# A change to a kernel

A Trainium2 kernel in raw Bass. Each change is traced through the code before it is run; then its result is given, and at the end why.

## The inputs

From the reference program:

~~~python
kernel_name = 'mk_gnn_preln_d2_gnn_r64_84ae25'
~~~

The reference program's inputs, by name, type and shape:

~~~text
x: float32 [50000, 128]
src: int32 [12500]
dst: int32 [12500]
edge_type_16: int32 [12500]
edge_type_5: int32 [12500]
L0_gnn_Ws: float32 [5, 128, 128]
L0_gnn_bs: float32 [5, 128]
L1_gnn_weight1: float32 [8, 128, 128]
L1_gnn_comp1: float32 [16, 8]
L1_gnn_root1: float32 [128, 128]
L1_gnn_bias1: float32 [128]
L1_gnn_ln1_g: float32 [128]
L1_gnn_ln1_b: float32 [128]
L1_gnn_weight2: float32 [8, 128, 128]
L1_gnn_comp2: float32 [16, 8]
L1_gnn_root2: float32 [128, 128]
L1_gnn_bias2: float32 [128]
L1_gnn_ln2_g: float32 [128]
L1_gnn_ln2_b: float32 [128]
~~~

## The kernel

This version passes the check below. Parts that the changes do not touch are left out, as marked.

~~~python
from contextlib import ExitStack
import concourse.bass as bass
from concourse import mybir
ALU = mybir.AluOpType
ACT = mybir.ActivationFunctionType
AX = mybir.AxisListType
F32 = mybir.dt.float32
BF16 = mybir.dt.bfloat16
I32 = mybir.dt.int32
N = 50000
E = 12500
D = 128
R1 = 16
B1 = 8
HEAD = 32
P = 125
TG = 4
NT = E // P
NG = NT // TG
GE = TG * P
NI = N // GE
BLK = 4
EPS = 1e-5
SLOPE = 0.1
# ... lines 25 to 31 stand in the diff
    with ctx:
        def sb(name, shape, dt=F32):
            return ctx.enter_context(nc.sbuf_tensor(name, shape, dt))
        def sem(name):
            return ctx.enter_context(nc.semaphore(name))
        def dram(name, shape, dt=F32):
            return nc.dram_tensor(name, shape, dt).ap()
        tab1 = dram("tab1", [2 * E, D])
        tab2 = dram("tab2", [2 * E, D])
        node_row = dram("node_row", [N, 1], I32)
        x1_dram = dram("x1_dram", [E, D])
        own1_dram = dram("own1_dram", [D, E])
        own2_dram = dram("own2_dram", [D, E])
        ident = sb("ident", [128, 128])
        identb = sb("identb", [128, 128], BF16)
        no_row = sb("no_row", [P, N // P], I32)
        anti = sb("anti", [128, 128])
        anti_t = sb("anti_t", [NT, NT])
        sel = sb("sel", [48, R1, 128], BF16)
        ones = sb("ones", [128, 128])
        onesb = sb("onesb", [128, 128], BF16)
        relno = sb("relno", [128, 1])
        runs = sb("runs", [128, 1])
        slotno = sb("slotno", [P, NT])
        blockno = sb("blockno", [128, 1])
        epst = sb("epst", [128, 1])
        wt = sb("wt", [128, 2, 9, 128])
        wsum = sb("wsum", [128, 18])
        w0t = sb("w0t", [128, 4 * HEAD])
        b0t = sb("b0t", [128, 1])
        ln = sb("ln", [128, 4])
        brow = sb("brow", [128, 2, 128])
        bcol = sb("bcol", [128, 2])
        bsum = sb("bsum", [128, 2])
# ... lines 66 to 75 stand in the diff
        found = sb("found", [P, NT])
        nowrow = sb("nowrow", [P, 2, 2 * TG], I32)
        nowsrc = sb("nowsrc", [P, 2, TG], I32)
        rowsrc = sb("rowsrc", [P, 2, TG], I32)
        hit = sb("hit", [P, NT])
        slotf = sb("slotf", [P, NT])
        dstb = sb("dstb", [128, 2, GE + 1], I32)
        et5b = sb("et5b", [128, 2, GE], I32)
        scaled = sb("scaled", [128, NS, GE])
        contc, hotc, runc, prodc = (scaled[:, m, :] for m in range(4))
        carryc = sb("carryc", [128, 1])
        flip = sb("flip", [NT, P])
        cnt_all = sb("cnt_all", [P, NT, 2 + BLK + R1])
        cnt_f = sb("cnt_f", [P, NT])
        cnt_b = sb("cnt_b", [P, NT])
        rdeg = sb("rdeg", [P, NT, BLK])
        coef = sb("coef", [P, NT, R1])
        coef3 = sb("coef3", [P, NT, 48], BF16)
        coef3g = sb("coef3g", [P, TG, 48], BF16)
        coeft = sb("coeft", [48, E], BF16)
        cont = sb("cont", [128, E], BF16)
        xin = sb("xin", [P, NX, TG, D])
        outr = sb("outr", [P, 2, TG, D])
        nd, nd1, nd2 = sb("nd", [P, TG, D]), sb("nd1", [P, TG, D]), sb("nd2", [P, TG, D])
        fd, fd1, fd2 = sb("fd", [128, GE]), sb("fd1", [128, GE]), sb("fd2", [128, GE])
        zd, zd2 = sb("zd", [128, GE]), sb("zd2", [128, GE])
        sq_d = sb("sq_d", [P, TG, D], BF16)
        sq_d2 = sb("sq_d2", [P, TG, D], BF16)
        st_d = sb("st_d", [P, TG, 6])
        mv_d, mv_d1, mv_d2 = sb("mv_d", [P, TG, 6]), sb("mv_d1", [P, TG, 6]), sb("mv_d2", [P, TG, 6])
        gat = sb("gat", [P, 2, 2 * TG, D])
        nowidx = sb("nowidx", [P, 2, 2 * TG], I32)
        nowout = sb("nowout", [P, TG], I32)
        ne = sb("ne", [P, TG, D])
        fe = sb("fe", [128, 2, GE])
        te = sb("te", [128, GE])
        ye = sb("ye", [P, TG, D])
        mask = sb("mask", [128, GE])
        msg = sb("msg", [128, GE])
        total = msg
        agg = sb("agg", [128, 2, GE])
        mean = sb("mean", [P, TG, D])
        carry = sb("carry", [128, 3])
        x1e = sb("x1e", [P, TG, D])
        x1b = sb("x1b", [P, 2, TG, D])
        ne2 = sb("ne2", [P, TG, D])
        own = sb("own", [128, 2, GE])
        te2 = sb("te2", [128, GE])
        fo = sb("fo", [128, GE])
        sq_e = sb("sq_e", [P, TG, D], BF16)
        st_e = sb("st_e", [P, TG, 6])
        st_t = sb("st_t", [P, TG, 6])
        mv_s = sb("mv_s", [P, TG, 6])
        mv_y = sb("mv_y", [P, TG, 6])
        mv_t = sb("mv_t", [P, TG, 6])
        bank = [ctx.enter_context(nc.psum_tensor(f"bank{i}", [128, 512], F32)) for i in range(8)]
        D1, D2, D3, E1, E2, E3 = bank[0:6]
# ... lines 133 to 144 stand in the diff
        coef_now, coef_turned, coef_ready = sem("coef_now"), sem("coef_turned"), sem("coef_ready")
# ... lines 146 to 152 stand in the diff
        d_sq, d_sd1, d_rs1, d_yn = sem("d_sq"), sem("d_sd1"), sem("d_rs1"), sem("d_yn")
        d_ynT, d_t, d_z = sem("d_ynT"), sem("d_t"), sem("d_z")
        d_y2, d_sq2, d_sd2, d_rs2, d_yn2 = (sem("d_y2"), sem("d_sq2"), sem("d_sd2"), sem("d_rs2"), sem("d_yn2"))
        d_yn2T, d_t2, d_z2, d_back, d_out = sem("d_yn2T"), sem("d_t2"), sem("d_z2"), sem("d_back"), sem("d_out")
        d_st = [sem("d_st0"), sem("d_st1")]
        now_ready = sem("now_ready")
        g_s = [sem("g_s0"), sem("g_s1")]
        g_d = [sem("g_d0"), sem("g_d1")]
        ld_e = [sem("ld_e0"), sem("ld_e1")]
        ld_x1 = [sem("ld_x10"), sem("ld_x11")]
        s_var, s_sd, s_rs = sem("s_var"), sem("s_sd"), sem("s_rs")
        s_norm = [sem("s_norm0"), sem("s_norm1")]
        t_x1 = [sem("t_x10"), sem("t_x11")]
        s_hT, s_h, s_m0, s_y = sem("s_hT"), sem("s_h"), sem("s_m0"), sem("s_y")
        s_sq, s_sd1, s_rs1, s_yn = sem("s_sq"), sem("s_sd1"), sem("s_rs1"), sem("s_yn")
        cont_ready, msg_ready, agg_ready, agg_T, carried, t_mean = (
            sem("cont_ready"), sem("msg_ready"), sem("agg_ready"), sem("agg_T"), sem("carried"), sem("t_mean"))
# ... lines 170 to 175 left out
        m_own, m_sum = sem("m_own"), sem("m_sum")
# ... lines 177 to 198 left out
                    c = m + first % 4
                    body(f * 4 + c, f * 2 + c // 2, c % 2, (f, c))
            for i in range(NG - tail, NG):
                at(i)
        def is_last(i):
            return type(i) is int and i == NG - 1
        def reuse(eng, s, n):
            if type(n) is not int or n > 0:
                eng.wait_ge(s, n)
        def counted(eng, reg):
            eng.reg_add(reg, reg, 1)
            return eng.snap(reg)
        def column(ap, i):
# ... lines 212 to 219 stand in the diff
            (h, a), (f, c) = half, four
            return (n, h + a // 2 if a > 1 else h, a % 2, f + c // NX if c >= NX else f, c % NX)
        def item_no(n):
            return item_at(n, (n // 2, n % 2), (n // NX, n % NX))
        def steps_p(i, k, q, four):
            f, c = four
            return [tuple(item_at(i + d, (k, q + d), (f, c + d)) for d in range(3))]
        def steps_a(i, k, q):
            items = [item_at(i * 2 + (NG + d), (i, NG + d), (k, 2 * q + NG + d)) for d in range(4)]
            return [items[0:3], items[1:4]]
        def steps_b(i, k, q, four):
            f, c = four
            left = NG - 1 - i if type(i) is int else 2
# ... lines 233 to 240 left out
        turn_bank = [E1, D1]
# ... lines 242 to 247 left out
            return [(kind, j, sub) for j in range(n)]
        def steps_in(text):
            return [(x[0], int(x[1:].rstrip("'")), int(x[-1] == "'")) for x in text.split()]
        ORDER_P = steps_in("C0 X0 Z0 X1 C1 Z1 C2 Y0 Z2 C3 X2 Y1 Y2 Z3 X3 Z4 Z5 Y3 Y4 X4 X5 C4 Z6 Y5 X6")
        ORDER_A = steps_in("G0 E0 Z0 X0 Y0 L0 X1 E1 Z1 Z2 Y1 X2 Y2 Z3 G1 Y3 Z4 X3 E2 Y4 E3 Z5 X4 G2 "
                           "I0 X5 Z6 Y5 X6 I1 G3 E4 Z0' Z1' L5 Z2' Y0' E5 X0' L6 G4 Z3' E6 X1' Y1' G5 X2' "
                           "Z4' X3' Y2' G6 Y3' Z5' X4' L7 E7 G7 Y4' E8 X5' Y5' Z6' X6'")
        ORDER_B = steps_in("X0 Z0 N0 N1 X1 Z1 U0 U1 M0 Y0 M1 Z2 U2 M2 M3 U3 Y1 M4 U4 M5 M6 I0 M7 Y2 X2 M8 Z3 X3 "
                           "U5 Y3 Z4 Y4 X4 M9 U6 M10 X5 Z5 U7 Y5 M11 Z6 X6")
        ORDER_C = steps_in("M0 M1 U0 U1 M2 M3 U2 U3 M4 U4 M5 M6 U5 M7 U6 U7 M8 U8 N0 N1 M9 U9 N2 M10 M11")
        THIRD = dict(Z=0, Y=1, X=2)
        START = stream("X", 7, 0) + merged(stream("Y", 6), stream("X", 7, 1))
        BARE = 6
# ... lines 261 to 269 stand in the diff
                n, _, par, _, r = item
                sp.wait_ge(d_out, n + 1)
                if type(n) is not int or n + NX < NI:
                    load_x(n + NX, r)
                sp.dma_start(dense_rows(out, n), outr[:, par, :, :]).then_inc(d_st[par], 16)
            for r in range(NX):
                load_x(r, r)
            for l, (root, v) in enumerate(((root1, v1), (root2, v2))):
                sp.dma_start(wt[:, l, 0, :], root).then_inc(ld_w, 16)
                sp.dma_start(wt[:, l, 1:9, :], v.rearrange("b i o -> i b o")).then_inc(ld_w, 16)
            for l, (b, g, be, comp) in enumerate(((bias1, g1, be1, comp1), (bias2, g2, be2, comp2))):
                sp.dma_start(brow[:, l, :], b.partition_broadcast(128)).then_inc(ld_w, 16)
                sp.dma_start(bcol[:, l:l + 1], b.unsqueeze(1)).then_inc(ld_w, 16)
                sp.dma_start(ln[:, 2 * l:2 * l + 1], g.unsqueeze(1)).then_inc(ld_w, 16)
                sp.dma_start(ln[:, 2 * l + 1:2 * l + 2], be.unsqueeze(1)).then_inc(ld_w, 16)
                sp.wait_ge(dve_const, 1)
                sp.dma_start(take[96:96 + R1, 2 + BLK + l * B1:2 + BLK + (l + 1) * B1], comp).then_inc(ld_w, 16)
            sp.dma_start(w0t[:, :].rearrange("i (r o) -> i r o", r=4),
                         w0[0:4, :, 0:HEAD].rearrange("r i o -> i r o")).then_inc(ld_w, 16)
            for r in range(4):
                sp.dma_start(b0t[r * HEAD:(r + 1) * HEAD, :], b0[r, 0:HEAD].unsqueeze(1)).then_inc(ld_w, 16)
            def load_count(i, q):
                for h, p0 in ((0, 0), (1, 32), (0, 64)):
                    sp.dma_start(dstb[p0:p0 + 32, q, :],
                                 dst_both[h, bass.ds(i * GE, GE + 1)].partition_broadcast(32)).then_inc(ld_cnt[q], 16)
                for h, p0 in ((0, 0), (1, 32), (0, 96)):
                    sp.dma_start(et5b[p0:p0 + 32, q, :],
                                 et_both[h, bass.ds(i * GE, GE)].partition_broadcast(32)).then_inc(ld_cnt[q], 16)
                sp.dma_start(et5b[64:96, q, :], et5[bass.ds(i * GE, GE)].partition_broadcast(32)).then_inc(ld_cnt[q], 16)
            sp.wait_ge(pool_const, 1)
# ... lines 300 to 309 left out
            def load_edges(i, q):
                sp.dma_start(dstb[:, q, :], dst_ext[bass.ds(i * GE, GE + 1)].partition_broadcast(128)).then_inc(ld_e[q], 16)
                sp.dma_start(et5b[:, q, :], et5[bass.ds(i * GE, GE)].partition_broadcast(128)).then_inc(ld_e[q], 16)
# ... lines 313 to 315 left out
            def store_sources(i, k, q):
                sp.wait_ge(s_norm[q], k + 1)
                sp.dma_start(rows_of(tab1, E, i), ne[:, :, :]).then_inc(st_ns, 16)
            store_sources(0, 0, 0)
            def pass_a(i, k, q):
# ... lines 321 to 326 left out
                sp.dma_start(rows_of(tab2, E, i), ye[:, :, :]).then_inc(st_zs, 16)
# ... lines 328 to 366 left out
                    reuse(sp, st_out, 16 * TG * i)
                    load_x1(i + 1, 1 - q)
            each_group(sp, pass_c)
        @block.gpsimd
        def _(pool):
            pool_reg = pool.alloc_register("pool_reg")
            pool.reg_mov(pool_reg, 0)
            out_reg = pool.alloc_register("out_reg")
            pool.reg_mov(out_reg, 0)
            row_reg = pool.alloc_register("row_reg")
            pool.reg_mov(row_reg, 0)
            used_reg = [pool.alloc_register("used0"), pool.alloc_register("used1")]
            for reg in used_reg:
# ... lines 380 to 393 stand in the diff
            nc.gpsimd.affine_select(out=anti_t[:, :], in_=anti_t[:, :], compare_op=ALU.not_equal, fill=1.0,
                                    base=-(NT - 1), pattern=[[1, NT]], channel_multiplier=1)
            nc.gpsimd.affine_select(out=anti[:, :], in_=anti[:, :], compare_op=ALU.not_equal, fill=1.0,
                                    base=-(P - 1), pattern=[[1, 128]], channel_multiplier=1).then_inc(pool_const, 1)
            for m in range(3):
                if m:
                    pool.wait_ge(pool_const, m + 1)
                nc.gpsimd.affine_select(out=sel[:, :, :], in_=sel[:, :, :], compare_op=ALU.not_equal, fill=1.0,
                                        base=-R1 * m, pattern=[[-1, R1], [0, 128]], channel_multiplier=1
                                        ).then_inc(pool_const, 1)
            pool.wait_ge(pool_const, 4)
            nc.gpsimd.affine_select(out=take[:, 2:2 + BLK], in_=take[:, 2:2 + BLK], compare_op=ALU.not_equal,
                                    fill=1.0, base=-64, pattern=[[-1, BLK]], channel_multiplier=1
                                    ).then_inc(pool_const, 1)
            def gather_x(i, k, q, j0):
                for j in range(j0, j0 + TG):
                    pool.indirect_dma_start(
                        out=gat[:, q, j, :], out_offset=None, in_=x,
                        in_offset=bass.IndirectOffsetOnAxis(ap=nowidx[:, q, j:j + 1], axis=0),
                    ).then_inc((g_s if j < TG else g_d)[q], 16)
            def next_indices(ap, i, q, n):
                nc.gpsimd.tensor_copy(nowidx[:, q, 0:n], column(ap, i)).then_inc(now_ready, 1)
# ... lines 416 to 422 stand in the diff
                again = type(k) is not int or k > 0
                used = counted(pool, used_reg[q]) if again else 0
                pool.wait_ge(idx_split, 1)
                if again:
                    pool.wait_ge(s_norm[q], used)
                pool.wait_ge(now_ready, copied)
                gather_x(i, k, q, 0)
            def gather_dests(i, k, q):
                again = type(k) is not int or k > 0
                used = pool.snap(used_reg[q]) if again else 0
                pool.wait_ge(idx_split, 1)
                if again:
                    pool.wait_ge(t_x1[q], used)
                gather_x(i, k, q, TG)
# ... lines 437 to 443 stand in the diff
                pool.wait_ge(tab_cleared, 16)
                pool.wait_ge(row_now, copied)
                for j in range(TG):
                    pool.indirect_dma_start(
                        out=node_row, out_offset=bass.IndirectOffsetOnAxis(ap=nowrow[:, q, j:j + 1], axis=0),
                        in_=nowrow[:, q, TG + j:TG + j + 1], in_offset=None, bounds_check=N - 1, oob_is_err=False,
                    ).then_inc(row_stored, 16)
# ... lines 451 to 457 stand in the diff
                pool.wait_ge(idx_split, 1)
                pool.wait_ge(src_now, copied)
                for j in range(TG):
                    pool.indirect_dma_start(
                        out=rowsrc[:, q, j:j + 1], out_offset=None, in_=node_row,
                        in_offset=bass.IndirectOffsetOnAxis(ap=nowsrc[:, q, j:j + 1], axis=0),
                    ).then_inc(looked[q], 16)
            def save_found(i, k, q):
                pool.wait_ge(looked[q], (k + 1) * 64)
                nc.gpsimd.tensor_copy(found[:, bass.ds(i * TG, TG)], rowsrc[:, q, :]).then_inc(found_now, 1)
            next_sources(0, 0, 0)
            gather_sources(0, 0, 0)
            gather_dests(0, 0, 0)
# ... lines 471 to 500 left out
            def gather_m(tab, i, k, q, l):
                reuse(pool, m_gT[q], k + (uses(q) if l else 0))
                pool.wait_ge(slots_ready, 1)
                next_indices(sidx, i, q, TG)
                copied = counted(pool, pool_reg)
                pool.wait_ge(idx_split, 1)
                pool.wait_ge(now_ready, copied)
                for j in range(TG):
                    pool.indirect_dma_start(
                        out=gat[:, q, j, :], out_offset=None, in_=tab,
                        in_offset=bass.IndirectOffsetOnAxis(ap=nowidx[:, q, j:j + 1], axis=0),
# ... lines 512 to 525 left out
            def scatter(i, q):
                reuse(pool, st_out, 16 * TG * i)
                done = counted(pool, out_reg)
                pool.wait_ge(slots_ready, 1)
                nc.gpsimd.tensor_copy(nowout[:, :], column(tidx, i)[:, 0:TG]).then_inc(out_now, 1)
                pool.wait_ge(slots_ready, 1)
                pool.wait_ge(out_now, done)
                pool.wait_ge(m_out, done)
                for j in range(TG):
                    pool.indirect_dma_start(
                        out=out, out_offset=bass.IndirectOffsetOnAxis(ap=nowout[:, j:j + 1], axis=0),
# ... lines 537 to 549 left out
        def _(act):
# ... lines 551 to 555 left out
            def squares(b, sq, mv, ready, n, summed, done):
                act.wait_ge(ready, n)
                for j in range(TG):
                    t = nc.scalar.activation(sq[:, j, :], b[0:P, j * D:(j + 1) * D], ACT.Square,
                                             accum_out=mv[:, j, SUM:SUM + 1])
                t.then_inc(summed, 1)
                root_of(mv, SUM, 1.0 / D, summed, n, done)
# ... lines 563 to 596 left out
            act.wait_ge(pool_const, 5)
            for n_, x_ in enumerate(START):
                if n_ == BARE:
                    act.wait_ge(ld_w, 16 * 19)
# ... lines 601 to 606 left out
            def edges(j, group):
# ... lines 608 to 616 left out
                elif j == 5:
                    bring(fe[:, 0, :], E1[:, 0:GE], s_hT, n, s_h, ACT.Relu)
            def pass_a(i, k, q):
                n = i + 1
                for x_ in ORDER_A:
# ... lines 622 to 624 left out
                    elif kind == "E":
                        edges(j, ahead(i, k, q))
                    elif (kind, j) == ("G", 0):
                        squares(E1, sq_e, mv_y, s_y, n, s_sq, s_sd1)
# ... lines 629 to 644 left out
            def messages(x_, group, l):
# ... lines 646 to 648 left out
                if x_[:2] == ("N", 1):
                    n = k + 1 + l * uses(q)
                    if l == 0:
                        reuse(act, m_mm, B1 * (i - 1))
                        bring(fe[:, q, :], E1[:, 0:GE], m_gT[q], n, m_g, ACT.Relu)
# ... lines 654 to 656 left out
            def edge_rows(x_, i, l):
                j, n = x_[1], i + 1 + l * NG
                if j == 3:
                    squares(E2, sq_e, mv_y, m_y, n, m_sq, m_sd)
                elif j == 6:
                    affine(te2[:, :], E2[:, 0:GE], l, m_ynT, n, m_tt)
# ... lines 663 to 669 left out
                            dense(x_, steps_b(i, k, q, four))
                        elif x_[0] in "MN":
                            messages(x_, message_group(x_[0], i, k, q, l), l)
                        elif x_[0] == "U":
                            edge_rows(x_, i, l)
                if l:
                    each_group(act, one, 3)
                else:
                    each_four(act, one, 2, 7)
            two_halves(ORDER_B, 0)
            two_halves(ORDER_C, 1)
        @block.tensor
        def _(pe):
# ... lines 683 to 700 stand in the diff
                                 start=True, stop=False)
                for j in range(TG):
                    e = slice(j * P, (j + 1) * P)
                    o = b[0:P, j * D:(j + 1) * D]
                    last = j == TG - 1
                    t = nc.tensor.matmul(o, cols[:, e], wt[:, l, 0, :], start=False, stop=last and more is None)
                    if more is not None:
                        t = nc.tensor.matmul(o, more[:, e], ident[:, :], start=False, stop=last)
                return t
            def dense(x_, steps):
                kind, j, sub = x_
                item = steps[sub][THIRD[kind]]
                if item is None:
# ... lines 714 to 733 left out
                elif (kind, j) == ("Z", 5):
                    pe.wait_ge(d_z2, n)
                    turn_back(D3, zd2).then_inc(d_back, 1)
# ... lines 737 to 740 left out
            def pass_p(i, k, q, four):
                for x_ in ORDER_P:
# ... lines 743 to 745 left out
                    elif (kind, j) == ("C", 3):
                        pe.wait_ge(cnt_prods, i + 1)
                        reuse(pe, cnt_saved, i)
                        for t_ in range(TG):
                            t = nc.tensor.matmul(E1[0:P, t_ * 32:t_ * 32 + 2 + BLK + R1],
                                                 prodc[:, t_ * P:(t_ + 1) * P], take[:, :], start=True, stop=True)
                        t.then_inc(cnt_summed, 1)
            each_four(pe, pass_p, 4, 1)
            pe.wait_ge(bwd_ready, 1)
            nc.tensor.matmul(E3[0:NT, 0:P], cnt_b[:, :], anti[0:P, 0:P], start=True, stop=True).then_inc(cnt_flipped, 1)
            pe.wait_ge(flip_saved, 1)
            nc.tensor.matmul(E3[0:P, 128:128 + NT], flip[:, :], anti_t[:, :], start=True, stop=True).then_inc(cnt_flipped, 1)
            def edges(j, group):
                if group is None:
                    return
                i, k, q = group
                n = i + 1
                if j == 4:
                    pe.wait_ge(s_norm[q], k + 1)
                    reuse(pe, s_yn, i)
                    turn_rows(E1, ne).then_inc(s_hT, 1)
# ... lines 767 to 777 stand in the diff
                n = i + 1
                for x_ in ORDER_A:
                    kind, j, _ = x_
                    if kind in "XYZ":
                        dense(x_, steps_a(i, k, q))
                    elif kind == "E":
                        edges(j, ahead(i, k, q))
                    elif (kind, j) == ("G", 6):
                        pe.wait_ge(t_norm, n)
                        reuse(pe, t_h, i)
                        turn_rows(E3, ne2).then_inc(t_hT, 1)
                    elif (kind, j) == ("L", 6):
                        pe.wait_ge(dve_const, 1)
# ... lines 791 to 797 left out
            def messages(x_, group, l):
# ... lines 799 to 801 left out
                j, m = x_[1], i + l * NG
                if x_[0] == "N":
                    if j == 0:
                        pe.wait_ge(g_s[q], (k + 1 + (1 + l) * uses(q)) * 64)
                        if l:
                            reuse(pe, m_t, i)
                        else:
                            reuse(pe, m_agg, m)
                        turn_rows(turn_bank[l], gat[:, q, :, :]).then_inc(m_gT[q], 1)
                elif j < B1 + NQ:
                    b = j - NQ
                    if b == 0:
                        pe.wait_ge(dve_const, 1)
# ... lines 815 to 821 stand in the diff
                                         grp(coeft, i, GE), start=True, stop=True).then_inc(m_bc, 1)
            def edge_rows(x_, i, k, q, l):
                j, n = x_[1], i + 1 + l * NG
                if j == 0:
                    pe.wait_ge(ld_e[q], (k + 1 + (2 + l) * uses(q)) * 16)
                    reuse(pe, m_out if l else m_tt, i)
                    nc.tensor.matmul(E2[:, 0:GE], wt[:, l, 0, :], own[:, q, :], start=True, stop=True
                                     ).then_inc(m_own, 1)
                elif j == 2:
                    pe.wait_ge(m_sum, n)
                    turn_back(E2, total).then_inc(m_y, 1)
                elif j == 5:
                    pe.wait_ge(m_yn, n)
                    turn_rows(E2, ye).then_inc(m_ynT, 1)
                elif j == 8 and l:
                    pe.wait_ge(m_z, n)
                    turn_back(E2, fo).then_inc(m_back, 1)
# ... lines 839 to 862 left out
        def _(dve):
            v = nc.vector
            steps = [0]
            def own_step(ins):
                steps[0] += 1
                ins.then_inc(prep, 1)
                dve.wait_ge(prep, steps[0])
            for t in (ident, identb, anti):
                v.memset(t[:, :], 0.0)
            v.memset(sel[:, :, :], 0.0)
            v.memset(anti_t[:, :], 0.0)
            v.memset(no_row[:, :], -1)
            v.memset(take[:, :], 0.0).then_inc(dve_const, 1)
            v.memset(ones[:, :], 1.0)
            v.memset(onesb[:, :], 1.0)
            v.memset(bias[:, :, :, :], 0.0)
            v.memset(carryc[:, :], 0.0)
            v.memset(runs[0:64, :], 0.0)
            v.memset(runs[64:128, :], 1.0)
            for r in range(4):
                v.memset(blockno[r * HEAD:(r + 1) * HEAD, :], float(r))
            v.memset(carry[:, :], 0.0).then_inc(dve_const, 1)
# ... lines 885 to 901 stand in the diff
            MEAN, VAR, SHIFT, SUM, ROOT, INV = range(6)
            stats_reg = dve.alloc_register("stats_reg")
            dve.reg_mov(stats_reg, 0)
            def moments(rows, st, mv, var):
                taken = counted(dve, stats_reg)
                for j in range(TG):
                    t = v.bn_stats(st[:, j, :], rows[:, j, :])
                t.then_inc(stats, 1)
                dve.wait_ge(dve_const, 1)
                dve.wait_ge(stats, taken)
                for j in range(TG):
                    t = v.bn_aggr(mv[:, j, MEAN:VAR + 1], st[:, j, :])
                t.then_inc(var, 1)
# ... lines 915 to 918 left out
            def scale_and_shift(mv, ready, n, done):
                inverse(mv, ready, n, done, 2)
                v.scalar_tensor_tensor(mv[:, :, SHIFT], mv[:, :, MEAN], -1.0, mv[:, :, INV], ALU.mult, ALU.mult
                                       ).then_inc(done, 1)
            def scale_rows(dst, b, mv, done):
                v.tensor_tensor(dst[:, :, :], rows4(b), mv[:, :, INV:INV + 1].to_broadcast([P, TG, D]),
                                ALU.mult).then_inc(done, 1)
            def leaky(dst, t_, ready, n, done):
                dve.wait_ge(ready, n)
                v.scalar_tensor_tensor(dst, t_, SLOPE, t_, ALU.mult, ALU.max).then_inc(done, 1)
            def dense(x_, steps_):
# ... lines 930 to 950 left out
                elif (kind, j) == ("Z", 6):
                    dve.wait_ge(d_back, n)
                    reuse(dve, d_st[par], h * 16)
                    v.tensor_tensor(outr[:, par, :, :], xin[:, r, :, :], rows4(D3), ALU.add).then_inc(d_out, 1)
# ... lines 955 to 958 left out
            dve.wait_ge(ld_w, 16 * 19)
            wv = wt[:, :, :, :].rearrange("p l b f -> p (l b) f")
            own_step(v.tensor_reduce(wsum[:, :], wv, AX.X, ALU.add))
            own_step(v.tensor_scalar(wsum[:, :], wsum[:, :], 1.0 / D, None, ALU.mult))
            own_step(v.tensor_tensor(wv, wv, wsum[:, :].unsqueeze(2).to_broadcast([128, 18, 128]), ALU.subtract))
            own_step(v.tensor_reduce(bsum[:, :], brow[:, :, :], AX.X, ALU.add))
            own_step(v.tensor_scalar(bsum[:, :], bsum[:, :], 1.0 / D, None, ALU.mult))
            own_step(v.tensor_tensor(bcol[:, :], bcol[:, :], bsum[:, :], ALU.subtract))
            own_step(v.tensor_tensor(brow[:, :, :], brow[:, :, :], bsum[:, :].unsqueeze(2).to_broadcast([128, 2, 128]),
                                     ALU.subtract))
            for m in range(3):
                own_step(v.tensor_copy(bpart[:, :, :], brow[0:96, :, :]))
# ... lines 971 to 973 left out
                own_step(v.tensor_tensor(brow[0:96, :, :], brow[0:96, :, :], bpart[:, :, :], ALU.subtract))
            v.tensor_copy(bsum[:, :], bsum[:, :]).then_inc(w_ready, 1)
            start(START[BARE:])
            def pass_p(i, k, q, four):
                n = i + 1
                for x_ in ORDER_P:
                    kind, j, _ = x_
                    if kind in "XYZ":
                        dense(x_, steps_p(i, k, q, four))
                    elif (kind, j) == ("C", 0):
                        dve.wait_ge(ld_cnt[q], (k + 1) * 112)
                        reuse(dve, cnt_summed, i)
                        v.tensor_tensor(contc[:, :], dstb[:, q, 1:GE + 1], dstb[:, q, 0:GE], ALU.is_equal)
                        v.tensor_scalar(hotc[:, :], et5b[:, q, :], relno[:, :], None, ALU.is_equal).then_inc(cnt_hot, 1)
                    elif (kind, j) == ("C", 1):
                        dve.wait_ge(cnt_hot, n)
                        reuse(dve, cnt_carry, i)
                        v.tensor_tensor_scan(runc[:, :], contc[:, :], hotc[:, :], carryc[:, :],
                                             ALU.mult, ALU.add).then_inc(cnt_run, 1)
# ... lines 993 to 999 stand in the diff
                        g = E1[0:P, 0:TG * 32].rearrange("p (t c) -> p t c", c=32)
                        now = bass.ds(i * TG, TG)
                        v.tensor_copy(cnt_all[:, now, :], g[:, :, 0:2 + BLK + R1]).then_inc(cnt_saved, 1)
            each_four(dve, pass_p, 4, 1)
            def edges(j, group):
                if group is None:
                    return
                i, k, q = group
                n = i + 1
                if j == 0:
                    dve.wait_ge(g_s[q], (k + 1) * 64)
                    moments(gat[:, q, :, :], st_e, mv_s, s_var)
                elif j == 1:
                    dve.wait_ge(ld_e[q], (k + 1) * 32)
                    v.tensor_scalar(mask[:, :], et5b[:, q, :], blockno[:, :], None, ALU.is_equal)
                    v.tensor_tensor(grp(cont, i, GE), dstb[:, q, 1:GE + 1], dstb[:, q, 0:GE], ALU.is_equal
# ... lines 1016 to 1018 left out
                elif j == 7:
                    dve.wait_ge(cont_ready, n)
                    dve.wait_ge(s_m0, n)
                    v.scalar_tensor_tensor(msg[:, :], E2[:, 0:GE], b0t[:, 0:1], mask[:, :], ALU.add, ALU.mult
# ... lines 1023 to 1025 left out
                    v.tensor_tensor_scan(agg[:, 0, :], grp(cont, i, GE), msg[:, :], carry[:, 2:3],
                                         ALU.mult, ALU.add).then_inc(agg_ready, 1)
                elif j == 8:
                    dve.wait_ge(agg_ready, n)
                    v.tensor_copy(carry[:, 2:3], agg[:, 0, GE - 1:GE]).then_inc(carried, 1)
# ... lines 1031 to 1035 left out
            own_step(v.tensor_scalar(rdeg[:, :, :], cnt_all[:, :, 2:2 + BLK], 1.0, None, ALU.max))
            own_step(v.reciprocal(rdeg[:, :, :], rdeg[:, :, :]))
            dve.wait_ge(cnt_flipped, 1)
            v.tensor_copy(flip[:, :], E3[0:NT, 0:P]).then_inc(flip_saved, 1)
            dve.wait_ge(cnt_flipped, 2)
            own_step(v.scalar_tensor_tensor(cnt_f[:, :], cnt_f[:, :], -1.0, E3[0:P, 128:128 + NT], ALU.add, ALU.add))
            own_step(v.reciprocal(cnt_b[:, :], cnt_f[:, :]))
            own_step(v.tensor_tensor(coef[:, :, :], cnt_all[:, :, 2 + BLK:2 + BLK + R1],
                                     cnt_b[:, :].unsqueeze(2).to_broadcast([P, NT, R1]), ALU.mult))
            for m in range(3):
                own_step(v.tensor_copy(coef3[:, :, m * R1:(m + 1) * R1], coef[:, :, :]))
                if m < 2:
                    own_step(v.tensor_tensor(coef[:, :, :], coef[:, :, :], coef3[:, :, m * R1:(m + 1) * R1],
# ... lines 1049 to 1051 left out
            def pass_a(i, k, q):
                n = i + 1
                for x_ in ORDER_A:
# ... lines 1055 to 1057 left out
                    elif kind == "E":
                        edges(j, ahead(i, k, q))
                    elif (kind, j) == ("G", 0):
                        dve.wait_ge(agg_T, n)
                        inv = rdeg[:, bass.ds(i * TG, TG), :].rearrange("p t r -> p (t r)")
                        v.tensor_tensor(mean[:, :, :].rearrange("p t (r c) -> p (t r) c", c=HEAD),
                                        E2[0:P, :].rearrange("p (r c) -> p r c", c=HEAD),
                                        inv.unsqueeze(2).to_broadcast([P, TG * BLK, HEAD]), ALU.mult
                                        ).then_inc(t_mean, 1)
                    elif (kind, j) == ("G", 1):
# ... lines 1068 to 1070 left out
                        v.tensor_tensor(x1e[:, :, :], gat[:, q, TG:2 * TG, :], mean[:, :, :], ALU.add
# ... lines 1072 to 1074 left out
                        scale_rows(ye, E1, mv_y, s_yn)
# ... lines 1076 to 1080 left out
                    elif (kind, j) == ("L", 5):
                        reuse(dve, coef_turned, i)
                        v.tensor_copy(coef3g[:, :, :], coef3[:, bass.ds(i * TG, TG), :]).then_inc(coef_now, 1)
            each_group(dve, pass_a)
            dve.wait_ge(found_now, NG)
            own_step(v.tensor_scalar(hit[:, :], found[:, :], -0.5, None, ALU.is_gt))
            own_step(v.tensor_tensor(slotf[:, :], found[:, :], slotno[:, :], ALU.subtract))
            own_step(v.tensor_tensor(slotf[:, :], slotf[:, :], hit[:, :], ALU.mult))
            own_step(v.tensor_tensor(slotf[:, :], slotf[:, :], slotno[:, :], ALU.add))
            v.tensor_copy(sidx[:, :, :], slotf[:, :].rearrange("p (g t) -> p g t", t=TG)).then_inc(slots_ready, 1)
            def messages(x_, group, l):
# ... lines 1092 to 1095 left out
                if x_[0] == "N":
                    if j == 2 and l:
                        reuse(dve, m_mm, B1 * (m - 1))
                        leaky(fe[:, q, :], te[:, :], m_t, i + 1, m_g)
                elif 1 <= j < 1 + B1:
                    b = j - 1
                    if b == 0:
                        dve.wait_ge(m_g, m + 1)
                    dve.wait_ge(m_bc, m * B1 + b + 1)
                    reuse(dve, m_mm, m * B1 + b + 1 - NS)
                    v.tensor_tensor(scaled[:, b % NS, :], fe[:, q, :], coef_bank[b % NQ][:, 0:GE], ALU.mult
                                    ).then_inc(m_sc, 1)
                elif j == B1 + NQ:
                    dve.wait_ge(m_mm, (m + 1) * B1)
                    reuse(dve, carried, m + NG)
                    v.tensor_tensor_scan(agg[:, q, :], grp(cont, i, GE), E1[:, 0:GE], carry[:, l:l + 1],
                                         ALU.mult, ALU.add).then_inc(m_agg, 1)
                    dve.wait_ge(m_agg, m + 1)
                    v.tensor_copy(carry[:, l:l + 1], agg[:, q, GE - 1:GE]).then_inc(carried, 1)
            def edge_rows(x_, i, k, q, l):
# ... lines 1116 to 1123 stand in the diff
                        reuse(dve, st_zn, 16 * i)
                    scale_rows(ye, E2, mv_y, m_yn)
                elif j == 7:
                    if l == 0:
                        reuse(dve, st_z, 16 * i)
                    leaky(fo[:, :], te2[:, :], m_tt, n, m_z)
                elif j == 9 and l:
                    dve.wait_ge(m_back, i + 1)
                    dve.wait_ge(ld_x1[q], (k + 1) * 16)
                    v.tensor_tensor(x1b[:, q, :, :], x1b[:, q, :, :], rows4(E2), ALU.add).then_inc(m_out, 1)
            def two_halves(order, l):
                for x_ in stream("N", 3) + stream("M", B1 + NQ + 1):
                    messages(x_, (0, 0, 0), l)
# ... lines 1137 to 1158 left out
_DRAM_INS = ["x", "src", "dst_ext", "dst_both", "et_both", "et5", "w0", "b0", "v1", "comp1", "root1", "bias1", "g1",
             "be1", "v2", "comp2", "root2", "bias2", "g2", "be2"]
def kernel(x, src, dst, edge_type_16, edge_type_5, L0_gnn_Ws, L0_gnn_bs, L1_gnn_weight1, L1_gnn_comp1,
# ... lines 1162 to 1168 left out
    arrays = {
        "x": x, "src": src,
        "dst_ext": np.concatenate([edge, dst, edge]),
# ... lines 1172 to 1185 left out
    out = nc.dram_tensor("out", (N, D), F32, kind="ExternalOutput").ap()
# ... lines 1187 to 1189 left out
~~~

## The check

Each version is built for the chip and then run in the instruction-level simulator with its race detector on. The run must end, and the outputs must be finite and agree with the reference within bounds. A version can fail by a data race, a semaphore race, a deadlock, NaN or inf, wrong values, a read of memory that it has not written, or a refusal by the build. The simulator fills memory that was never written with NaN and refuses most reads of bytes that still belong to an earlier tile.

## Change 1, to the kernel above

~~~diff
--- before.py
+++ after.py
@@ -25,7 +25,6 @@
 NS = 4
 NQ = 3
 NX = 4
-SRC_, DST_, OUT_ = 0, 1, 2
 def gnn_kernel(nc, x, src, dst_ext, dst_both, et_both, et5, w0, b0, v1, comp1, root1, bias1, g1, be1,
                v2, comp2, root2, bias2, g2, be2, out):
     ctx = ExitStack()
@@ -66,10 +65,8 @@
         bpart = sb("bpart", [96, 2, 128], BF16)
         bias = sb("bias", [96, 2, TG, 128], BF16)
         take = sb("take", [128, 2 + BLK + 2 * B1])
-        raw = sb("raw", [NT, 3, P], I32)
-        rawf = sb("rawf", [NT, 3, P])
-        turn = sb("turn", [NT, 3, P])
-        lastf = sb("lastf", [NT, P])
+        lastf = sb("lastf", [P, NG, TG])
+        nextd = sb("nextd", [P, NG, TG], I32)
         gidx = sb("gidx", [P, NG, 2 * TG], I32)
         sidx = sb("sidx", [P, NG, TG], I32)
         tidx = sb("tidx", [P, NG, 2 * TG], I32)
@@ -133,12 +130,12 @@
         hot_bank = bank[6]
         coef_bank = bank[5:8]
         rows4 = lambda b: b[0:P, :].rearrange("p (t f) -> p t f", f=D)
-        ld_idx, ld_w = sem("ld_idx"), sem("ld_w")
+        ld_w = sem("ld_w")
         ld_cnt = [sem("ld_cnt0"), sem("ld_cnt1")]
         pool_const, dve_const = sem("pool_const"), sem("dve_const")
         prep = sem("prep")
         w_ready = sem("w_ready")
-        idx_split, idx_turned, idx_ready = sem("idx_split"), sem("idx_turned"), sem("idx_ready")
+        idx_split, idx_ready = sem("idx_split"), sem("idx_ready")
         cnt_hot, cnt_run, cnt_prods, cnt_summed, cnt_saved, cnt_carry = (
             sem("cnt_hot"), sem("cnt_run"), sem("cnt_prods"), sem("cnt_summed"), sem("cnt_saved"), sem("cnt_carry"))
         bwd_ready, cnt_flipped, flip_saved = sem("bwd_ready"), sem("cnt_flipped"), sem("flip_saved")
@@ -146,7 +143,7 @@
         tab_cleared, row_now, row_stored = sem("tab_cleared"), sem("row_now"), sem("row_stored")
         src_now, found_now = sem("src_now"), sem("found_now")
         looked = [sem("looked0"), sem("looked1")]
-        slots_ready, dests_ready = sem("slots_ready"), sem("dests_ready")
+        slots_ready = sem("slots_ready")
         d_x = [sem(f"d_x{r}") for r in range(NX)]
         stats, d_var, d_sd, d_rs, d_norm = (sem("stats"), sem("d_var"), sem("d_sd"), sem("d_rs"), sem("d_norm"))
         d_hT, d_h, d_y = sem("d_hT"), sem("d_h"), sem("d_y")
@@ -212,8 +209,16 @@
             return ap[:, i, :] if type(i) is int else ap[:, bass.ds(i, 1), :].squeeze(1)
         def grp(ap, i, n):
             return ap[:, bass.ds(i * n, n)]
+        def tiles(ap):
+            return ap.rearrange("c (t p) -> c t p", p=P)
+        def in_tiles(ap):
+            return ap.rearrange("c (p t) -> c t p", p=P)
+        def in_edges(ap):
+            return ap.rearrange("c (t p) -> c p t", p=P)
+        def edges_of(ap):
+            return ap.rearrange("c (p t) -> c p t", p=P)
         def rows_of(t, r0, i):
-            return t[bass.ds(i * GE + r0, GE), :].rearrange("(t p) f -> p t f", p=P)
+            return t[bass.ds(i * GE + r0, GE), :].rearrange("(p t) f -> p t f", p=P)
         def dense_rows(t, n):
             return t[bass.ds(n * GE, GE), :].rearrange("(p t) f -> p t f", p=P)
         def item_at(n, half, four):
@@ -261,9 +266,6 @@
         first_items = lambda x_: item_no(x_[2])
         @block.sync
         def _(sp):
-            sp.dma_start(raw[:, SRC_, :], src.rearrange("(t p) -> t p", p=P)).then_inc(ld_idx, 16)
-            sp.dma_start(raw[:, DST_, :], dst_ext[1:1 + E].rearrange("(t p) -> t p", p=P)).then_inc(ld_idx, 16)
-            sp.dma_start(raw[:, OUT_, :], dst_ext[2:2 + E].rearrange("(t p) -> t p", p=P)).then_inc(ld_idx, 16)
             def load_x(n, r):
                 sp.dma_start(xin[:, r, :, :], dense_rows(x, n)).then_inc(d_x[r], 16)
             def store_out(item):
@@ -380,14 +382,19 @@
                 pool.reg_mov(reg, 0)
             look_reg = pool.alloc_register("look_reg")
             pool.reg_mov(look_reg, 0)
+            def edge_ints(t):
+                return t.rearrange("(g p t) -> p g t", p=P, t=TG)
+            pool.dma_start(gidx[:, :, 0:TG], edge_ints(src)).then_inc(idx_ready, 16)
+            pool.dma_start(gidx[:, :, TG:2 * TG], edge_ints(dst_ext[1:1 + E])).then_inc(idx_ready, 16)
+            pool.dma_start(nextd[:, :, :], edge_ints(dst_ext[2:2 + E])).then_inc(idx_ready, 16)
             pool.wait_ge(dve_const, 1)
             nc.gpsimd.affine_select(out=ident[:, :], in_=ident[:, :], compare_op=ALU.not_equal, fill=1.0,
                                     base=0, pattern=[[-1, 128]], channel_multiplier=1)
             nc.gpsimd.affine_select(out=identb[:, :], in_=identb[:, :], compare_op=ALU.not_equal, fill=1.0,
                                     base=0, pattern=[[-1, 128]], channel_multiplier=1)
             exact = dict(allow_small_or_imprecise_dtypes=True)
-            nc.gpsimd.iota(slotno[:, :], [[P, NT]], base=E, channel_multiplier=1, **exact)
-            nc.gpsimd.iota(tidx[:, :, TG:2 * TG], [[TG * P, NG], [P, TG]], base=0, channel_multiplier=1)
+            nc.gpsimd.iota(slotno[:, :], [[GE, NG], [1, TG]], base=E, channel_multiplier=TG, **exact)
+            nc.gpsimd.iota(tidx[:, :, TG:2 * TG], [[GE, NG], [1, TG]], base=0, channel_multiplier=TG)
             nc.gpsimd.iota(relno[:, :], [[0, 1]], base=0, channel_multiplier=1, **exact)
             nc.gpsimd.iota(dstb[:, :, :], [[0, 2], [1, GE + 1]], base=0, channel_multiplier=0)
             nc.gpsimd.memset(epst[:, :], EPS)
@@ -416,7 +423,7 @@
             def next_sources(i, k, q):
                 reuse(pool, g_s[q], 64 * k)
                 reuse(pool, g_d[q], 64 * k)
-                pool.wait_ge(idx_ready, 1)
+                pool.wait_ge(idx_ready, 48)
                 next_indices(gidx, i, q, 2 * TG)
             def gather_sources(i, k, q):
                 copied = counted(pool, pool_reg)
@@ -437,7 +444,7 @@
             def next_rows(i, q):
                 if type(i) is not int or i > 1:
                     pool.wait_ge(row_stored, 64 * (i - 1))
-                pool.wait_ge(dests_ready, 1)
+                pool.wait_ge(idx_split, 1)
                 nc.gpsimd.tensor_copy(nowrow[:, q, :], column(tidx, i)).then_inc(row_now, 1)
             def store_rows(i, q):
                 copied = counted(pool, row_reg)
@@ -451,7 +458,7 @@
             def next_lookup(i, q):
                 if type(i) is not int or i > 1:
                     pool.wait_ge(found_now, i - 1)
-                pool.wait_ge(idx_ready, 1)
+                pool.wait_ge(idx_ready, 48)
                 nc.gpsimd.tensor_copy(nowsrc[:, q, :], column(gidx, i)[:, 0:TG]).then_inc(src_now, 1)
             def look_up(i, q):
                 copied = counted(pool, look_reg)
@@ -683,18 +690,14 @@
             pe_reg = pe.alloc_register("pe_reg")
             pe.reg_mov(pe_reg, 0)
             pe.wait_ge(pool_const, 5)
-            pe.wait_ge(idx_split, 1)
-            for m in range(3):
-                t = nc.tensor.transpose(E1[0:P, m * 128:m * 128 + NT], turn[:, m, :],
-                                        ident[0:NT, 0:NT])
-            t.then_inc(idx_turned, 1)
             def turn_rows(b, rows):
                 for j in range(TG):
                     t = nc.tensor.transpose(b[:, j * P:(j + 1) * P], rows[:, j, :], ident[0:P, 0:P])
                 return t
-            def turn_back(b, cols):
+            def turn_back(b, cols, by_edge=False):
                 for j in range(TG):
-                    t = nc.tensor.transpose(b[0:P, j * D:(j + 1) * D], cols[:, j * P:(j + 1) * P], ident[:, :])
+                    c = cols[:, j:GE:TG] if by_edge else cols[:, j * P:(j + 1) * P]
+                    t = nc.tensor.transpose(b[0:P, j * D:(j + 1) * D], c, ident[:, :])
                 return t
             def rows_out(b, cols, l, more=None):
                 nc.tensor.matmul(b[0:P, :], onesb[0:96, 0:P], bias[:, l, :, :].rearrange("p t f -> p (t f)"),
@@ -767,11 +770,12 @@
                 elif j == 6:
                     pe.wait_ge(s_h, n)
                     reuse(pe, t_mean, i)
-                    nc.tensor.matmul(E2[:, 0:GE], w0t[:, :], fe[:, 0, :], start=True, stop=True).then_inc(s_m0, 1)
+                    nc.tensor.matmul(in_tiles(E2[:, 0:GE]), w0t[:, :], tiles(fe[:, 0, :]), start=True, stop=True
+                                     ).then_inc(s_m0, 1)
                     rows_out(E1, fe[:, 0, :], 0).then_inc(s_y, 1)
                 elif j == 8:
                     pe.wait_ge(agg_ready, n)
-                    turn_back(E2, agg[:, 0, :]).then_inc(agg_T, 1)
+                    turn_back(E2, agg[:, 0, :], by_edge=True).then_inc(agg_T, 1)
             for j in range(9):
                 edges(j, (0, 0, 0))
             def pass_a(i, k, q):
@@ -815,7 +819,7 @@
                         reuse(pe, m_agg, m)
                     if b >= 0:
                         pe.wait_ge(m_sc, m * B1 + b + 1)
-                        nc.tensor.matmul(E1[:, 0:GE], wt[:, l, 1 + b, :], scaled[:, b % NS, :],
+                        nc.tensor.matmul(in_tiles(E1[:, 0:GE]), wt[:, l, 1 + b, :], tiles(scaled[:, b % NS, :]),
                                          start=(b == 0), stop=(b == B1 - 1)).then_inc(m_mm, 1)
                     if b + NQ < B1:
                         nc.tensor.matmul(coef_bank[(b + NQ) % NQ][:, 0:GE], sel[:, l * B1 + b + NQ, :],
@@ -885,17 +889,11 @@
             dve.wait_ge(dve_const, 2)
             v.memset(take[0:32, 0:1], 1.0)
             v.memset(take[32:64, 1:2], 1.0).then_inc(dve_const, 1)
-            dve.wait_ge(ld_idx, 48)
-            own_step(v.tensor_copy(rawf[:, :, :], raw[:, :, :]))
-            v.tensor_copy(turn[:, 0:2, :], rawf[:, 0:2, :])
-            own_step(v.tensor_tensor(lastf[:, :], rawf[:, DST_, :], rawf[:, OUT_, :], ALU.is_equal))
-            v.scalar_tensor_tensor(turn[:, 2, :], lastf[:, :], float(1 << 20), rawf[:, DST_, :], ALU.mult, ALU.add
-                                   ).then_inc(idx_split, 1)
-            dve.wait_ge(idx_turned, 1)
-            tb = lambda m: E1[0:P, m * 128:m * 128 + NT].rearrange("p (g t) -> p g t", t=TG)
-            v.tensor_copy(gidx[:, :, 0:TG], tb(0))
-            v.tensor_copy(gidx[:, :, TG:2 * TG], tb(1)).then_inc(idx_ready, 1)
-            v.tensor_copy(tidx[:, :, 0:TG], tb(2)).then_inc(dests_ready, 1)
+            dve.wait_ge(idx_ready, 48)
+            own_step(v.tensor_tensor(lastf[:, :, :], gidx[:, :, TG:2 * TG], nextd[:, :, :], ALU.is_equal))
+            v.scalar_tensor_tensor(tidx[:, :, 0:TG], lastf[:, :, :], float(1 << 20), gidx[:, :, TG:2 * TG],
+                                   ALU.mult, ALU.add).then_inc(idx_split, 1)
+            dve.wait_ge(pool_const, 1)
             for r in range(1, 4):
                 own_step(v.tensor_scalar(relno[32 * r:32 * r + 32, :], relno[32 * r:32 * r + 32, :], -32.0 * r, None,
                                          ALU.add))
@@ -993,7 +991,7 @@
                     elif (kind, j) == ("C", 2):
                         dve.wait_ge(cnt_run, n)
                         v.tensor_copy(carryc[:, :], runc[:, GE - 1:GE]).then_inc(cnt_carry, 1)
-                        v.scalar_tensor_tensor(prodc[:, :], hotc[:, :], runs[:, :], runc[:, :], ALU.max, ALU.mult
+                        v.scalar_tensor_tensor(in_edges(prodc), edges_of(hotc), runs[:, :], edges_of(runc), ALU.max, ALU.mult
                                                ).then_inc(cnt_prods, 1)
                     elif (kind, j) == ("C", 4):
                         dve.wait_ge(cnt_summed, n)
@@ -1116,8 +1114,8 @@
                 j, n = x_[1], i + 1 + l * NG
                 if j == 1:
                     dve.wait_ge(m_own, n)
-                    v.scalar_tensor_tensor(total[:, :], E2[:, 0:GE], bcol[:, l:l + 1], agg[:, q, :],
-                                           ALU.add, ALU.add).then_inc(m_sum, 1)
+                    v.scalar_tensor_tensor(tiles(total[:, :]), tiles(E2[:, 0:GE]), bcol[:, l:l + 1],
+                                           in_tiles(agg[:, q, :]), ALU.add, ALU.add).then_inc(m_sum, 1)
                 elif j == 4:
                     inverse(mv_y, m_sd, n, m_rs)
                     if l == 0:
~~~

### Trace

1. Hunks in order.
 - Constants `SRC_, DST_, OUT_` go.
 - `raw`, `rawf`, `turn` go; `lastf` becomes [125, 25, 4] and `nextd` int32 [125, 25, 4] is new.
 - Semaphores `ld_idx`, `idx_turned`, `dests_ready` go.
 - Helpers `tiles`, `in_tiles`, `in_edges`, `edges_of` are added; `rows_of` becomes "(p t) f -> p t f".
 - SP loses three index loads; Pool gains three DMAs into `gidx` and `nextd`, with `idx_ready` += 16 each.
 - Both iotas use strides GE, 1 and channel multiplier TG.
 - The `idx_ready` waits become 48; `next_rows` waits on `idx_split`.
 - PE loses the index transposes on E1; `turn_back` gains `by_edge`.
 - The E2 and E1 matmuls write through `in_tiles`; `agg` is turned back by edge.
 - DVE computes `tidx` directly and waits on `pool_const` 1.
 - `prodc` and `total` get permuted patterns.

2. New order. NT = 12500/125 = 100, NG = 25, GE = 500. Slot (p, g, t) used to hold edge g·500 + t·125 + p; now it holds g·500 + 4p + t. `edge_ints` is "(g p t) -> p g t" with p=125, t=4, so partition p, group g, column t reads edge g·500 + 4p + t. `slotno` gives E + 500g + t + 4p, and `tidx` upper gives 500g + t + 4p. Row transfers through `rows_of` use the same map. These agree.

3. Index hand-off. Do three DMAs sharing `idx_ready` make an early wait possible? Every printed waiter asks for 48, the whole total, so no partial sum passes; the Trainium skill says only the full count means all data landed. The types match, int32 to int32, so no cast arises. DVE then computes `lastf`, waits through `own_step`, and writes `tidx` with `idx_split`. `gather_sources` waits `idx_split`, while `next_rows` reads both halves of `tidx` after `idx_split`. The upper half comes from a Pool iota with the same partition split, before the Pool copy. On each Q7 core that order holds for its own partitions, and Pool's own waits on `pool_const` 2, 3 and 4, raised by selects after the iota, stand between the iota and the copy.

4. Removed waits. DVE used to reach `relno` after `idx_turned`, which followed PE's `pool_const` 5. Is `relno` written first now? The iota of `relno` precedes the `anti` select that carries `.then_inc(pool_const, 1)`; the new `dve.wait_ge(pool_const, 1)` stands directly before the `relno` arithmetic. Each core finishes its share of the iota before its share of the `anti` select, and the increment needs all eight cores. The wait covers it.

5. Deadlock? Pool issues its DMAs, then waits `dve_const` 1, raised by the early `take` memset. DVE next waits `idx_ready` 48, fed by those DMAs, then `pool_const` 1, fed by Pool after `dve_const` 1. There is no cycle. PE's removed transposes also remove E1's early use, so nobody waits for `idx_turned`, and no printed line still names it.

6. Block sums in pass A. `fe` comes from `turn_rows`, so column t·125 + p holds edge 4p + t. The matmul reads `tiles(fe)` as [128, 4, 125] and writes `in_tiles(E2)` as [128, 4, 125], element (t, p) at column 4p + t. E2 is therefore in edge order, as `mask` and `cont` are, and `agg` follows by scan. `cols[:, j:GE:TG]` takes columns j, j+4, …, 125 of them, landing at partitions p of block j. The output of 500 fp32 values stays inside one 2 KiB bank. The map is right.

7. Relation sums. `scaled` holds tile order; `in_tiles(E1[:, 0:GE])` receives `tiles(scaled)`, both [128, 4, 125], so the scan sees edge order. `total` is written as `tiles(total)` from `tiles(E2)` and `in_tiles(agg)`, all [128, 4, 125]; `own` is consumed in tile order. The line building `own` is left out. `in_tiles` as a PSUM output steps 4 elements, or 16 bytes, aligned for fp32, and stays in partition.

8. The count product. At C2 the line is `v.scalar_tensor_tensor(in_edges(prodc), edges_of(hotc), runs[:, :], edges_of(runc), ALU.max, ALU.mult)`. The helper `in_edges` is "c (t p) -> c p t": its shape is [128, 125, 4], with element (p, t) at column 125t + p. `edges_of` is "c (p t) -> c t p": its shape is [128, 4, 125], with element (t, p) at column 4p + t. Does the pair agree? The output has free dims (125, 4) and both inputs have (4, 125). They hold 500 elements each but not the same shape. The text of `edges_of` is identical to that of `in_tiles`, whose partner is `tiles`, not `in_edges`.

9. What if only the element streams counted? Output element k goes to column 125·(k mod 4) + k//4. Input element k comes from column 4·(k mod 125) + k//125. For k = 0 both name edge 0. For k = 1 the output is column 125, meaning p = 0, t = 1, edge 1; the input is column 4, edge 4. For k = 125 the output is column 125 + 31 (p = 31, t = 1, edge 125) while the input is column 1, edge 1. For k = 499 both name edge 499. Nearly every count would sit at another edge of its group, and `cnt_all`, hence `rdeg` and `coef`, would be wrong. So no reading lets the result stand: the operand shapes are refused, or the mean divisors are wrong.

10. Which comes first? Elsewhere the kernel reshapes to equal shapes even for plain copies: `sidx[:, :, :]` from `slotf[...]` viewed as "p (g t) -> p g t", and `mean` viewed "p (t r) c" to meet its inputs. A [128, 125, 4] result from [128, 4, 125] inputs breaks that agreement. The Trainium skill does not say whether the builder compares shapes.

11. Remaining check: count reversal. Edge E-1-e maps g to 24-g, p to 124-p, t to 3-t, so column 4g+t goes to 99-(4g+t). `anti` and `anti_t` still reverse both axes properly.

12. Weighing. Index loading, synchronisation and the other permutations hold in the printed lines. The C2 instruction mixes (125, 4) with (4, 125) on every trip. The forecast is refusal of that instruction while the kernel is built; if the shapes were let through, wrong values would follow with certainty.

Verdict before the run: the build refuses it (chance of passing: 4 in 100).

### Result

The version passed the check. It also gave the right result on a Trainium2 chip.

## Why change 1 passed

A near version failed with a data race:

~~~text
RaceCondition: Single-core race (core 0)
READ(relno) without proper synchronization with prior op WRITE(relno) which is Pool instruction #13, but this READ is only synchronized with Pool instructions through #4.
Prior Instruction I-896 :  PL Iota out=[dt.float32@relno_set:[[1, 128], [1, 1]]] pattern=[[0, 1]] base=0 channel_multiplier=1 
[cut]
~~~

From that version to this one:

~~~diff
--- before.py
+++ after.py
@@ -894,4 +894,5 @@
             v.scalar_tensor_tensor(tidx[:, :, 0:TG], lastf[:, :, :], float(1 << 20), gidx[:, :, TG:2 * TG],
                                    ALU.mult, ALU.add).then_inc(idx_split, 1)
+            dve.wait_ge(pool_const, 1)
             for r in range(1, 4):
                 own_step(v.tensor_scalar(relno[32 * r:32 * r + 32, :], relno[32 * r:32 * r + 32, :], -32.0 * r, None,
~~~

The riskiest spot is `relno`. Pool writes it with `nc.gpsimd.iota(relno[:, :], ...)`, and DVE then adds `-32.0 * r` to it in place.

In the kernel before the change, DVE reached that loop after `dve.wait_ge(idx_turned, 1)`. PE raised `idx_turned` only after `pe.wait_ge(pool_const, 5)`, so the iota was covered through PE. The change removes that chain. What remains, `dve.wait_ge(idx_ready, 48)`, covers only the three DMAs that Pool issues before the iota.

The near version lacks only `dve.wait_ge(pool_const, 1)`. Its message names the iota, Pool instruction #13, as the write, with the read synchronized only through #4. It does not name the reader; likely it is the first `tensor_scalar` on `relno`.

The added wait closes this. `pool_const` first rises with the `anti` select, which stands after the iota. Both cover 128 partitions from partition 0, so each core finishes its iota share first, and the GPSIMD page makes completion need all eight cores. The rule, a cross-engine read needs a wait covering the write, comes from the message.

The count product also holds: `in_edges` and `edges_of` both give [128, 125, 4], pairing column 125t + p with edge 4p + t.

The trace in hindsight. Step 8 went wrong. It quoted `edges_of` as "c (p t) -> c t p" and called its text identical to that of `in_tiles`. The printed helper is `return ap.rearrange("c (p t) -> c p t", p=P)`, and of the two only `in_tiles` ends in "c t p". The misquotation was not checked against the diff.

With the printed text, element (p, t) of `edges_of(hotc)` and `edges_of(runc)` is column 4p + t, and element (p, t) of `in_edges(prodc)` is column 125t + p, in equal shapes. That is exactly the edge-to-tile turn needed.

Steps 9, 10 and 12 rest on the misreading: the wrong-count table, the shape disagreement and the forecast refusal all fall. For k = 1, output column 125 receives input column 1, the same edge 1. The second fault named there, wrong counts, is not in the passing version.

Step 4 was right: it found the lost chain through `idx_turned` and the wait that replaces it, the place the near version failed.

To carry over. When a change removes a cross-engine hand-off, list the other writes its wait chain covered, as for `relno` here, and find the line that covers each now. Before calling two permuted views mismatched, copy each helper's pattern from its printed definition.
